# A change to a kernel

A Trainium2 kernel in raw Bass. Each change is traced through the code before it is run; then its result is given, and at the end why.

## The inputs

From the reference program:

~~~python
kernel_name = 'mk_dlrm_tower_d1_rec_r8_6a2ced'
~~~

The reference program's inputs, by name, type and shape:

~~~text
dense_ctx: float32 [2048, 16]
ids: int32 [2048, 39]
tbl_0: float32 [125000, 16]
tbl_1: float32 [125000, 16]
tbl_2: float32 [1250, 16]
tbl_3: float32 [12500, 16]
tbl_4: float32 [125000, 16]
tbl_5: float32 [12500, 16]
tbl_6: float32 [12500, 16]
tbl_7: float32 [125000, 16]
tbl_8: float32 [1250, 16]
tbl_9: float32 [125000, 16]
tbl_10: float32 [125000, 16]
tbl_11: float32 [1000, 16]
tbl_12: float32 [12500, 16]
tbl_13: float32 [12500, 16]
tbl_14: float32 [1000, 16]
tbl_15: float32 [1250, 16]
tbl_16: float32 [125000, 16]
tbl_17: float32 [125000, 16]
tbl_18: float32 [12500, 16]
tbl_19: float32 [1000, 16]
tbl_20: float32 [1000, 16]
tbl_21: float32 [12500, 16]
tbl_22: float32 [12500, 16]
tbl_23: float32 [125000, 16]
tbl_24: float32 [1000, 16]
tbl_25: float32 [12500, 16]
tbl_26: float32 [1250, 16]
tbl_27: float32 [1250, 16]
tbl_28: float32 [1250, 16]
tbl_29: float32 [125000, 16]
tbl_30: float32 [1000, 16]
tbl_31: float32 [1000, 16]
tbl_32: float32 [125000, 16]
tbl_33: float32 [125000, 16]
tbl_34: float32 [12500, 16]
tbl_35: float32 [125000, 16]
tbl_36: float32 [12500, 16]
tbl_37: float32 [12500, 16]
tbl_38: float32 [1250, 16]
W_top1: float32 [272, 512]
b_top1: float32 [512]
W_top2: float32 [512, 256]
b_top2: float32 [256]
W_top3: float32 [256, 1]
L0_rec_w0: float32 [39, 39, 128]
L0_rec_w1: float32 [39, 64, 128]
L0_rec_w2: float32 [39, 64, 128]
L0_rec_b0: float32 [128]
L0_rec_b1: float32 [128]
L0_rec_b2: float32 [128]
~~~

## The kernel

This version passes the check below. Lines that stand in the diff are not repeated here, as marked.

~~~python
from contextlib import ExitStack
import numpy as np
import concourse.bass as bass
from concourse import mybir
FIELDS, DIM, BATCH = 39, 16, 2048
SIZE = 128
KEPT = SIZE // 2
ROWS = 128
BLOCKS = BATCH // ROWS
HALF = DIM // 2 * ROWS
BLOCK_COLS = DIM * ROWS
BANK = 512
SHIFTS = FIELDS // 2 + 1
SHORT_0, LAST_0 = 3, 6
# ... lines 15 to 25 stand in the diff
    if t == (SHORT_0 if layer == 0 else SHORT_K):
        return 32 if layer == 0 else 64
    return 128
# ... lines 29 to 83 stand in the diff
    ALU, ACT, AX = mybir.AluOpType, mybir.ActivationFunctionType, mybir.AxisListType
    whole_list = [(l, t) for l in UNITS for t in range(UNITS[l]) if t not in SPLIT[l]]
    split_list = [(l, t) for l in UNITS for t in range(UNITS[l]) if t in SPLIT[l]]
    whole_0 = sum(l == 0 for l, t in whole_list)
    split_0 = sum(l == 0 for l, t in split_list)
    out_rows = out.rearrange("(a b) c -> a (b c)", b=ROWS)
    x0_dram = nc.dram_tensor("x0_dram", [BLOCKS, 2 * FIELDS, BLOCK_COLS], f32)
    with ExitStack() as ctx:
        def sb(name, shape, dtype=f32):
            return ctx.enter_context(nc.sbuf_tensor(name, shape, dtype))
        def sem(name):
# ... lines 95 to 105 stand in the diff
        w_whole = sb("w_whole", [128, len(whole_list), SIZE])
        w_hi = sb("w_hi", [128, len(split_list), SIZE], f32r)
# ... lines 108 to 114 stand in the diff
        top1_sb = sb("top1_sb", [128, 2, TOP1])
        top1c_sb = sb("top1c_sb", [CONTEXT, TOP1])
        top2_sb = sb("top2_sb", [128, TOP1 // 128, TOP2])
        top3_sb = sb("top3_sb", [128, TOP2 // 128])
        tb1_sb = sb("tb1_sb", [128, TOP1 // 128])
        tb2_sb = sb("tb2_sb", [128, TOP2 // 128])
        bias_sb = sb("bias_sb", [128, 3])
        h1 = sb("h1", [128, TOP1 // 128, ROWS])
        h2 = sb("h2", [128, TOP2 // 128, ROWS])
        y_sb = sb("y_sb", [1, ROWS])
        eye_sb = sb("eye_sb", [128, 128])
        acc = ctx.enter_context(nc.psum_tensor("acc", [128, 2, HALF], f32))
        turned = ctx.enter_context(nc.psum_tensor("turned", [128, 2, BANK], f32))
        top_a = ctx.enter_context(nc.psum_tensor("top_a", [128, TOP1 // 128, ROWS], f32))
        top_b = ctx.enter_context(nc.psum_tensor("top_b", [128, TOP1 // 128, ROWS], f32))
        raw = x0_rep[:, :, 0:SIZE]
        raw_direct = x0_rep[:, :, SIZE:2 * SIZE]
        raw_mirror = x0_rep[:, :, 2 * SIZE:3 * SIZE]
        SHORT_AT = slice(64, 96)
        pair_short = x0_rep[SHORT_AT, SHORT_K, :]
        consts_loaded = sem("consts_loaded")
        cin_weights_loaded = sem("cin_weights_loaded")
        pair_sums_ready = sem("pair_sums_ready")
        w_hi_ready = sem("w_hi_ready")
        weights_ready = sem("weights_ready")
        ids_loaded = sem("ids_loaded")
        gathered = sem("gathered")
        turned_ready = sem("turned_ready")
# ... lines 143 to 151 stand in the diff
        unit_done = sem("unit_done")
        phase_taken = sem("phase_taken")
        half_reduced = sem("half_reduced")
        sums_ready = sem("sums_ready")
        context_loaded = sem("context_loaded")
        x_taken = sem("x_taken")
        stack_ready = sem("stack_ready")
        top1_done, top2_done, top3_done = sem("top1_done"), sem("top2_done"), sem("top3_done")
        h1_ready, h2_ready, y_ready = sem("h1_ready"), sem("h2_ready"), sem("y_ready")
        y_stored = sem("y_stored")
        waited, gather_waited = sem("waited"), sem("gather_waited")
        N_CONSTS = 10
        N_CIN = 4
        TURNS = HALF // BANK
        block = ctx.enter_context(nc.Block())
        @block.sync
        def _(sp):
            for dst, src in ((raw_direct[:, 0:UNITS_0, :], w0), (raw_mirror[:, 0:UNITS_0, :], w0_mirror),
                             (w_whole[:, whole_0:, :], w12_whole),
                             (raw[:, split_0:len(split_list), :], w12_split)):
                sp.dma_start(dst, src).then_inc(cin_weights_loaded, 16)
            def pairs_from(j, half, field, outer, inner):
                base = x0_dram[bass.ds(j, 1), field:field + 1, half * HALF:(half + 1) * HALF]
                return bass.AP(base.tensor, base.offset, [[outer[0] * BLOCK_COLS, outer[1]],
                                                          [inner[0] * BLOCK_COLS, inner[1]], [1, HALF]])
            def load_pair_slot(j, half, item, before):
# ... lines 178 to 224 stand in the diff
            for dst, src in ((top1_sb[:], top1), (top1c_sb[:], top1_context), (top2_sb[:], top2),
                             (top3_sb[:], top3), (tb1_sb[:], top_bias1), (tb2_sb[:], top_bias2)):
                sp.dma_start(dst, src).then_inc(consts_loaded, 16)
            sp.dma_start(context_sb[:], context[0]).then_inc(context_loaded, 16)
# ... lines 229 to 247 stand in the diff
                                 ).then_inc(context_loaded, 16)
            with sp.Fori(0, BLOCKS - 1) as j:
                section_loads(j, LOOP)
            section_loads(BLOCKS - 1, LAST)
        @block.gpsimd
        def _(pool):
            def gather(j):
                pool.dma_start(ids_sb[:], ids[bass.ds(j * ROWS, ROWS), :]).then_inc(ids_loaded, 16)
                pool.wait_ge(ids_loaded, 16 * (j + 1))
                pool.sem_inc(gather_waited, 1)
                for f in range(FIELDS):
                    pool.indirect_dma_start(
                        out=emb[:, f * DIM:(f + 1) * DIM], out_offset=None, in_=tables[f],
                        in_offset=bass.IndirectOffsetOnAxis(ap=ids_sb[:, f:f + 1].bitcast(u32), axis=0),
                    ).then_inc(gathered, 16)
            gather(0)
            with pool.Fori(1, BLOCKS) as j:
                pool.wait_ge(gathered, 16 * FIELDS * j)
                pool.wait_ge(turned_ready, TURNS * j)
                gather(j)
        @block.vector
        def _(dve):
            dve.wait_ge(cin_weights_loaded, 16 * N_CIN)
            for t in range(UNITS_0):
                if (0, t) in whole_list:
                    to = w_whole[:, whole_list.index((0, t)), :]
                else:
                    to = raw[:, split_list.index((0, t)), :]
                nc.vector.tensor_tensor(to, raw_direct[:, t, :], raw_mirror[:, t, :],
                                        ALU.add).then_inc(pair_sums_ready, 1)
            dve.wait_ge(pair_sums_ready, UNITS_0)
            for k in range(len(split_list)):
                nc.vector.tensor_copy(w_hi[:, k, :], raw[:, k, :]).then_inc(w_hi_ready, 1)
            dve.wait_ge(w_hi_ready, len(split_list))
            for k, (l, t) in enumerate(split_list):
                at = SHORT_AT if (l, t) == (0, SHORT_0) else slice(0, rows_of(l, t))
                to = w_hi if (l, t) == (0, SHORT_0) else w_lo
# ... lines 285 to 295 stand in the diff
                    lo = prod_hi[64:128, ring, :]
                elif u.rows == 32:
                    at, lo = SHORT_AT, prod_hi[32:64, ring, :]
                nc.vector.tensor_tensor(lo, prod[at, section.p_slot(u), :], prod_hi[at, ring, :].bitcast(f32),
                                        ALU.subtract).then_inc(lo_ready, 1)
            def reduce_half(j, n, which, half, phase_no):
                src = (direct01, direct2)[which]
                dst = (sums, part_sums)[half]
                dve.wait_ge(phase_taken, phase_no)
                nc.vector.tensor_reduce(dst[:, which, :], src[:].rearrange("p (d b) -> p b d", b=ROWS),
                                        AX.X, ALU.add).then_inc(half_reduced, 1)
                if half == B:
                    dve.wait_ge(half_reduced, j * 4 + n)
# ... lines 309 to 363 stand in the diff
                if section is LOOP:
                    ev[(5, 6)] = [(j, 4, 1, B, phases + 5)]
                return ev
            with dve.Fori(0, BLOCKS - 1) as j:
# ... lines 368 to 374 stand in the diff
                n = j * TURNS + g
                act.wait_ge(turned_ready, n + 1)
                nc.scalar.copy(x0_sb[:, g * BANK:(g + 1) * BANK],
                               turned[0:2 * FIELDS, g, :]).then_inc(turned_taken, 1)
            def last_phase(section, ph):
                layer = section.phases[ph][0] if ph >= 0 else 1
# ... lines 381 to 388 stand in the diff
                    nc.scalar.activation(x[KEPT:128, :], z[kept, :], ACT.Relu,
                                         bias=b[kept, :]).then_inc(x_taken, 1)
            def take_results(section, ph, j):
                layer, z, b = last_phase(section, ph)
# ... lines 393 to 398 stand in the diff
            def top_relu1(j):
                act.wait_ge(top1_done, j + 1)
                for m in range(TOP1 // 128):
                    last = nc.scalar.activation(h1[:, m, :], top_a[:, m, :], ACT.Relu, bias=tb1_sb[:, m:m + 1])
                last.then_inc(h1_ready, 1)
            def top_relu2(j):
                act.wait_ge(top2_done, j + 1)
                for m in range(TOP2 // 128):
                    last = nc.scalar.activation(h2[:, m, :], top_b[:, m, :], ACT.Relu, bias=tb2_sb[:, m:m + 1])
                last.then_inc(h2_ready, 1)
            def store_y(j):
                act.wait_ge(top3_done, j + 1)
                nc.scalar.copy(y_sb[:], top_b[0:1, TOP2 // 128, :]).then_inc(y_ready, 1)
# ... lines 412 to 444 stand in the diff
                ev[(5, 17)] = [lambda: store_y(j)]
                section_scalar(j, LOOP, ev)
# ... lines 447 to 453 stand in the diff
            store_y(j)
            act.wait_ge(y_stored, 16 * BLOCKS)
        @block.tensor
        def _(pe):
            emb_by_dim = emb[:].rearrange("p (r q) -> p q r", q=DIM // 2)
            def turn(j, g, first=False):
                if g == 0:
                    pe.wait_ge(gathered, (j + 1) * (16 * FIELDS))
                if not first:
                    pe.wait_ge(turned_taken, j * TURNS + (g - 1))
                for q in range(4):
                    last = nc.tensor.transpose(turned[0:2 * FIELDS, g, q * ROWS:(q + 1) * ROWS],
                                               emb_by_dim[:, 4 * g + q, :], eye_sb[:])
                last.then_inc(turned_ready, 1)
            def top_layer1(j):
                pe.wait_ge(sums_ready, 2 * (j + 1))
                pe.wait_ge(context_loaded, 16 * (j + 1))
                for m in range(TOP1 // 128):
                    cols = slice(m * 128, (m + 1) * 128)
                    nc.tensor.matmul(top_a[:, m, :], top1_sb[:, 0, cols], sums[:, 0, :], start=True, stop=False)
                    nc.tensor.matmul(top_a[:, m, :], top1_sb[:, 1, cols], sums[:, 1, :], start=False, stop=False)
                    last = nc.tensor.matmul(top_a[:, m, :], top1c_sb[:, cols], context_sb[:],
                                            start=False, stop=True)
                last.then_inc(top1_done, 1)
            def top_layer2(j):
                pe.wait_ge(h1_ready, j + 1)
                for m in range(TOP2 // 128):
                    for k in range(TOP1 // 128):
                        last = nc.tensor.matmul(top_b[:, m, :], top2_sb[:, k, m * 128:(m + 1) * 128],
                                                h1[:, k, :], start=k == 0, stop=k == TOP1 // 128 - 1)
                last.then_inc(top2_done, 1)
            def top_layer3(j):
                pe.wait_ge(h2_ready, j + 1)
                for k in range(TOP2 // 128):
                    last = nc.tensor.matmul(top_b[0:1, TOP2 // 128, :], top3_sb[:, k:k + 1], h2[:, k, :],
# ... lines 489 to 503 stand in the diff
                                 64: [(w_hi, prod_hi, 128), (w_lo, prod_hi, 64)],
                                 32: [(w_hi, prod_hi, 96)]}[u.rows]
# ... lines 506 to 512 stand in the diff
                        for c in range(HALF // BANK):
                            cols = slice(c * BANK, (c + 1) * BANK)
                            last = nc.tensor.matmul(acc[:, slot, cols], w[0:rows, k, :], p[0:rows, ring, cols],
# ... lines 516 to 522 stand in the diff
                turn(0, g, first=True)
            pe.wait_ge(weights_ready, 1)
            section_matmuls(None, FIRST, {})
            with pe.Fori(0, BLOCKS - 1) as j:
                ev = {(0, g): [lambda g=g: turn(j + 1, g)] for g in range(TURNS)}
                ev[(5, 5)] = [lambda: top_layer1(j)]
                ev[(5, 9)] = [lambda: top_layer2(j)]
                ev[(5, 13)] = [lambda: top_layer3(j)]
                section_matmuls(j, LOOP, ev)
            j = BLOCKS - 1
            section_matmuls(j, LAST, {})
            top_layer1(j)
            top_layer2(j)
            top_layer3(j)
def pair_indices():
    none = FIELDS * FIELDS
    one = np.full((128, UNITS_0), none)
    other = one.copy()
    def put(row, t, i, shift):
        k = (i + shift) % FIELDS
        if i < FIELDS:
            one[row, t] = FIELDS * i + k
            if shift > 0:
                other[row, t] = FIELDS * k + i
    for t, first in FIRST_SHIFT.items():
        for row in range(128):
            put(row, t, row // 4, first + row % 4)
    for row in range(128):
        put(row, LAST_0, 32 + row % 8, row // 8)
    for row in range(96):
        put(row, SHORT_0, 32 + row % 32 // 4, 16 + row % 4)
    return one, other
def unit_weights(w, t):
    rows = w[first_field(t) * KEPT:first_field(t) * KEPT + rows_of(1, t)]
    return np.concatenate([rows, rows]) if t == SHORT_K else rows
def kernel(**inputs):
    import concourse.bacc as bacc
    from concourse.bass_utils import run_bass_kernel_spmd
    a = {name: np.asarray(value) for name, value in inputs.items()}
    one, other = pair_indices()
    flat0 = np.concatenate([a["L0_rec_w0"].reshape(FIELDS * FIELDS, SIZE), np.zeros((1, SIZE), np.float32)])
    w1 = a["L0_rec_w1"].reshape(FIELDS * KEPT, SIZE)
    w12 = {1: np.concatenate([w1[:, KEPT:], w1[:, :KEPT]], axis=1),
           2: a["L0_rec_w2"].reshape(FIELDS * KEPT, SIZE)}
    b1 = a["L0_rec_b1"]
    top1 = a["W_top1"]
    arrays = {
        "ids": a["ids"],
        **{f"tbl_{f}": a[f"tbl_{f}"] for f in range(FIELDS)},
        "w0": flat0[one],
        "w0_mirror": flat0[other],
        "w12_whole": np.stack([unit_weights(w12[l], t) for l in (1, 2) for t in range(UNITS_K)
                               if t not in SPLIT[l]], axis=1),
        "w12_split": np.stack([unit_weights(w12[l], t) for l in (1, 2) for t in range(UNITS_K)
                               if t in SPLIT[l]], axis=1),
        "bias0": a["L0_rec_b0"].reshape(SIZE, 1),
        "bias1": np.concatenate([b1[KEPT:], b1[:KEPT]]).reshape(SIZE, 1),
        "bias2": a["L0_rec_b2"].reshape(SIZE, 1),
        "top1": np.stack([np.concatenate([top1[KEPT:2 * KEPT], top1[:KEPT]]),
                          top1[2 * KEPT:4 * KEPT]], axis=1),
        "top1_context": top1[4 * KEPT:],
        "top2": a["W_top2"].reshape(TOP1 // 128, 128, TOP2).transpose(1, 0, 2),
        "top3": a["W_top3"].reshape(TOP2 // 128, 128).T,
        "top_bias1": a["b_top1"].reshape(TOP1 // 128, 128).T,
        "top_bias2": a["b_top2"].reshape(TOP2 // 128, 128).T,
        "context": a["dense_ctx"].reshape(BLOCKS, ROWS, CONTEXT).transpose(0, 2, 1),
        "eye": np.eye(128, dtype=np.float32),
    }
    arrays = {name: np.ascontiguousarray(x) for name, x in arrays.items()}
    nc = bacc.Bacc("TRN2", target_bir_lowering=False, num_devices=1)
    aps = {name: nc.dram_tensor(name, x.shape, mybir.dt.from_np(x.dtype), kind="ExternalInput").ap()
           for name, x in arrays.items()}
    out = nc.dram_tensor("y", (BATCH, 1), mybir.dt.float32, kind="ExternalOutput").ap()
    tables = [aps.pop(f"tbl_{f}") for f in range(FIELDS)]
    build(nc, aps.pop("ids"), tables, **aps, out=out)
    result = run_bass_kernel_spmd(nc, [arrays], core_ids=[0])
    return result.results[0]["y"]
~~~

## The check

Each version is built for the chip and then run in the instruction-level simulator with its race detector on. The run must end, and the outputs must be finite and agree with the reference within bounds. A version can fail by a data race, a semaphore race, a deadlock, NaN or inf, wrong values, a read of memory that it has not written, or a refusal by the build. The simulator fills memory that was never written with NaN and refuses most reads of bytes that still belong to an earlier tile.

## Change 1, to the kernel above

~~~diff
--- before.py
+++ after.py
@@ -15,11 +15,19 @@
 FIRST_SHIFT = {0: 0, 1: 4, 2: 8, 4: 12, 5: 16}
 SHORT_K = 10
 CONTEXT, TOP1, TOP2 = 16, 512, 256
-UNITS = {0: 7, 1: 20, 2: 20}
+SPLIT = {0: (SHORT_0,), 1: (0, 4, 7, SHORT_K, 13, 15, 18), 2: (0, 4, 7, SHORT_K, 13, 15, 18)}
+LOADS = [(0, 1), (2, 3), (4, 5), (6, 7), (8, 9), (SHORT_K,), (19,), (11, 12), (13, 14), (15, 16), (17, 18)]
+GROUPS = {0: [(0,), (1,), (2,), (4,), (5,), (SHORT_0,), (LAST_0,)]}
+for layer in (1, 2):
+    GROUPS[layer] = [group for load in LOADS
+                     for group in ([(t,) for t in load] if set(load) & set(SPLIT[layer]) else [load])]
+UNITS = {layer: sum(map(len, groups)) for layer, groups in GROUPS.items()}
 UNITS_0, UNITS_K = UNITS[0], UNITS[1]
-GROUPS = [(0, 1), (2, 3), (4, 5), (6, 7), (8, 9), (10,), (11, 12), (13, 14), (15, 16), (17, 18), (19,)]
-SPLIT = {0: (1, SHORT_0, 5), 1: (1, 4, 7, SHORT_K, 12, 14, 17), 2: (1, 4, 7, SHORT_K, 12, 14, 17)}
-P_RING, PART_RING, PAIR_RING = 4, 2, 4
+OWN_LAST, IN_X1 = LAST_0 + 1, 5
+PAIR_SLOT = {0: 0, 1: 1, 2: 2, 4: 3, SHORT_0: 0, LAST_0: 1, OWN_LAST: 2}
+RELOADED = {SHORT_0: 0, LAST_0: 1, OWN_LAST: 2}
+PAIR_SLOTS = 4
+P_RING, PART_RING = 6, 2
 LAG = 1
 KEPT_AT, RESULTS_AT = 3, 4
 def rows_of(layer, t):
@@ -29,55 +37,74 @@
 def first_field(t):
     return 2 * t - (t > SHORT_K)
 class Unit:
-    def __init__(self, layer, t, phase, n, s):
-        self.layer, self.t, self.phase, self.n = layer, t, phase, n
+    def __init__(self, layer, t, phase, i, n, s, g, place):
+        self.layer, self.t, self.phase = layer, t, phase
+        self.i, self.n, self.g = i, n, g
+        self.s = s
+        self.place = place
         self.rows = rows_of(layer, t)
         self.split = t in SPLIT[layer]
-        self.s = s
 class Section:
     def __init__(self, phases, last=False, first=False):
-        self.phases, self.units, self.first = phases, [], first
-        s = 0
+        self.phases, self.first = phases, first
+        self.units, self.groups = [], []
+        place = s = 0
         for ph, (layer, half) in enumerate(phases):
-            for t in range(UNITS[layer]):
-                self.units.append(Unit(layer, t, ph, len(self.units), s))
-                s += self.units[-1].split
+            i = 0
+            for group in GROUPS[layer]:
+                made = []
+                for t in group:
+                    made.append(Unit(layer, t, ph, i, len(self.units), s, len(self.groups), place))
+                    self.units.append(made[-1])
+                    i, s, place = i + 1, s + made[-1].split, place + 1
+                self.groups.append(made)
+            place += place % 2
         self.splits = s
-        passed = 0 if last else -len(self.units) % P_RING
-        self.passed_at = [len(self.units) * (i + 1) // (passed + 1) for i in range(passed)]
-        self.s_shift = 0 if last else s
-        self.tail = [Unit(1, t, -1, t - UNITS_K, sum(x < t for x in SPLIT[1]) - len(SPLIT[1]))
-                     for t in range(UNITS_K)]
-    def at(self, phase, t):
-        return next(u.n for u in self.units if u.phase == phase and u.t == t)
+        self.place_shift = 0 if last else -place % P_RING
+        self.s_shift = 0 if last else -s % PART_RING
+        self.tail = []
+        if not first:
+            last_1 = Section([(1, A)], first=True)
+            for u in last_1.units:
+                self.tail.append(Unit(1, u.t, -1, u.i, u.n - len(last_1.units), u.s - last_1.splits,
+                                      u.g - len(last_1.groups), u.place - len(last_1.units)))
+    def unit(self, phase, t):
+        return next(u for u in self.units if u.phase == phase and u.t == t)
+    def begins(self, phase):
+        u = next(u for u in self.units if u.phase == phase)
+        return u.n, u.g
+    def ends(self, phase):
+        return 0 if phase < 0 else max(u.n for u in self.units if u.phase == phase) + 1
     def needs_last_phase(self, phase):
         if phase == 0:
             return False
         layer, half = self.phases[phase]
         return self.phases[phase - 1] == (layer - 1, half)
     def p_slot(self, u):
-        return (u.n + sum(u.n >= x for x in self.passed_at)) % P_RING
+        return (u.place + (self.place_shift if u.n >= 0 else 0)) % P_RING
     def part_slot(self, u):
-        return u.s % PART_RING if u.n < 0 else (u.s - self.s_shift) % PART_RING
+        return (u.s + (self.s_shift if u.n >= 0 else 0)) % PART_RING
     def before(self, u, slot, chosen):
-        known = ([] if self.first else self.tail) + self.units
-        same = [x for x in known if x.n < u.n and chosen(x) and slot(x) == slot(u)]
+        same = [x for x in self.tail + self.units if x.n < u.n and chosen(x) and slot(x) == slot(u)]
         return same[-1] if same else None
 A, B = 0, 1
 FIRST = Section([(0, A), (1, A)], first=True)
 LOOP = Section([(0, B), (2, A), (1, B), (0, A), (2, B), (1, A)])
 LAST = Section([(0, B), (2, A), (1, B), (2, B)], last=True)
-def counts_before(section, j):
-    if section is FIRST:
-        return 0, 0, 0
-    return (j * len(LOOP.units) + len(FIRST.units), j * LOOP.splits + FIRST.splits,
-            j * len(LOOP.phases) + len(FIRST.phases))
+assert LOOP.place_shift == 0 and LOOP.s_shift == 0, "the loop's sections must begin alike"
+class Counts:
+    def __init__(self, section, j):
+        def so_far(of):
+            return 0 if section is FIRST else j * of(LOOP) + of(FIRST)
+        self.units = so_far(lambda x: len(x.units))
+        self.groups = so_far(lambda x: len(x.groups))
+        self.splits = so_far(lambda x: x.splits)
+        self.phases = so_far(lambda x: len(x.phases))
+        self.kept = so_far(lambda x: sum(layer < 2 for layer, _ in x.phases))
 def halves_before(section, phase, j):
     if section is FIRST:
         return 0
     return j * 2 + (1 if section.phases[phase][1] == B else 2)
-def kept_before(section, j):
-    return 0 if section is FIRST else j * sum(layer < 2 for layer, _ in LOOP.phases) + len(FIRST.phases)
 def build(nc, ids, tables, w0, w0_mirror, w12_whole, w12_split, bias0, bias1, bias2,
           top1, top1_context, top2, top3, top_bias1, top_bias2, context, eye, out):
     f32, f32r, i32, u32 = mybir.dt.float32, mybir.dt.float32r, mybir.dt.int32, mybir.dt.uint32
@@ -95,11 +122,12 @@
             return ctx.enter_context(nc.semaphore(name))
         x0_rep = sb("x0_rep", [128, UNITS_K, HALF])
         pair_rep = sb("pair_rep", [128, HALF])
-        pair_shift = sb("pair_shift", [128, PAIR_RING, HALF])
+        pair_shift = sb("pair_shift", [128, PAIR_SLOTS, HALF])
         x1 = sb("x1", [128, HALF])
         x2 = sb("x2", [128, HALF])
         direct01 = sb("direct01", [128, HALF])
         direct2 = sb("direct2", [128, HALF])
+        x0_sb = direct2[0:2 * FIELDS, :]
         prod = sb("prod", [128, P_RING, HALF])
         prod_hi = sb("prod_hi", [128, PART_RING, HALF], f32r)
         prod_lo = sb("prod_lo", [128, PART_RING, HALF], f32r)
@@ -108,7 +136,6 @@
         w_lo = sb("w_lo", [128, len(split_list), SIZE], f32r)
         ids_sb = sb("ids_sb", [ROWS, FIELDS], i32)
         emb = sb("emb", [ROWS, FIELDS * DIM])
-        x0_sb = sb("x0_sb", [2 * FIELDS, HALF])
         sums = sb("sums", [128, 2, ROWS])
         part_sums = sb("part_sums", [128, 2, ROWS])
         context_sb = sb("context_sb", [CONTEXT, ROWS])
@@ -143,9 +170,10 @@
         turned_taken = sem("turned_taken")
         x0_stored = sem("x0_stored")
         pair_rep_loaded = sem("pair_rep_loaded")
-        shift_loaded = [sem(f"shift_loaded{r}") for r in range(PAIR_RING)]
+        shift_loaded = [sem(f"shift_loaded{r}") for r in range(PAIR_SLOTS)]
+        pair_x1_loaded = sem("pair_x1_loaded")
         pair_short_loaded = sem("pair_short_loaded")
-        x0_rep_loaded = [sem(f"x0_rep_loaded{g}") for g in range(len(GROUPS))]
+        x0_rep_loaded = [sem(f"x0_rep_loaded{g}") for g in range(len(LOADS))]
         prod_ready = sem("prod_ready")
         hi_ready = sem("hi_ready")
         lo_ready = sem("lo_ready")
@@ -178,47 +206,47 @@
                 if before is not None:
                     sp.wait_ge(prod_ready, before)
                     sp.sem_inc(waited, 1)
-                slot = pair_shift[:, item % PAIR_RING, :]
+                slot = x1[:] if item == IN_X1 else pair_shift[:, PAIR_SLOT[item], :]
+                loaded = pair_x1_loaded if item == IN_X1 else shift_loaded[PAIR_SLOT[item]]
                 if item in FIRST_SHIFT:
                     src = pairs_from(j, half, FIRST_SHIFT[item], (1, 32), (1, 4))
                 elif item == SHORT_0:
-                    slot, src = pair_shift[SHORT_AT, item % PAIR_RING, :], pairs_from(j, half, 48, (1, 8), (1, 4))
+                    slot, src = slot[SHORT_AT], pairs_from(j, half, 48, (1, 8), (1, 4))
                 elif item == LAST_0:
                     src = pairs_from(j, half, 32, (1, 16), (1, 8))
                 else:
                     src = pairs_from(j, half, 32, (0, 16), (1, 8))
-                sp.dma_start(slot, src).then_inc(shift_loaded[item % PAIR_RING], 16)
+                sp.dma_start(slot, src).then_inc(loaded, 16)
             def load_x0_rep(j, half, g, before):
                 if before is not None:
                     sp.wait_ge(prod_ready, before)
                     sp.sem_inc(waited, 1)
-                t = GROUPS[g][0]
+                t, n = LOADS[g][0], len(LOADS[g])
                 for r in range(rows_of(1, t) // KEPT):
-                    sp.dma_start(x0_rep[r * KEPT:(r + 1) * KEPT, t:t + len(GROUPS[g]), :],
-                                 pairs_from(j, half, first_field(t) + r, (0, KEPT), (2, len(GROUPS[g])))
+                    sp.dma_start(x0_rep[r * KEPT:(r + 1) * KEPT, t:t + n, :],
+                                 pairs_from(j, half, first_field(t) + r, (0, KEPT), (2, n))
                                  ).then_inc(x0_rep_loaded[g], 16)
             def store_x0(j):
                 sp.wait_ge(turned_taken, TURNS * (j + 1))
                 sp.sem_inc(waited, 1)
                 for copy in (0, 1):
                     to = x0_dram[bass.ds(j, 1), copy * FIELDS:(copy + 1) * FIELDS, :]
-                    sp.dma_start(to.rearrange("a f (h n) -> (a f h) n", h=2), x0_sb[:]).then_inc(x0_stored, 16)
+                    sp.dma_start(to.rearrange("a f (h n) -> (a f h) n", h=2), x0_sb).then_inc(x0_stored, 16)
                 sp.wait_ge(x0_stored, 32 * (j + 1))
                 sp.sem_inc(waited, 1)
             def load_layer0(j, half, section, phase, section_j):
-                units = counts_before(section, section_j)[0]
-                at = section.at(phase, 0)
-                before = None if section is FIRST else units + at - UNITS_K
+                groups, begin = Counts(section, section_j).groups, section.begins(phase)[1]
+                before = None if section is FIRST else groups + begin - min(len(GROUPS[1]), len(GROUPS[2]))
                 if before is not None:
                     sp.wait_ge(prod_ready, before)
                     sp.sem_inc(waited, 1)
                 sp.dma_start(pair_rep[:], pairs_from(j, half, 0, (1, 32), (0, 4))).then_inc(pair_rep_loaded, 16)
-                for item in range(3):
+                for item in (0, 1, 2, 4):
                     load_pair_slot(j, half, item, None)
                 sp.dma_start(pair_short, pairs_from(j, half, 32, (1, 8), (0, 4))).then_inc(pair_short_loaded, 16)
-                load_pair_slot(j, half, SHORT_0, None)
-                for item in range(PAIR_RING, UNITS_0 + 1):
-                    load_pair_slot(j, half, item, units + at + item - PAIR_RING + 1)
+                load_pair_slot(j, half, IN_X1, None if section is FIRST else groups + begin)
+                for item, user in RELOADED.items():
+                    load_pair_slot(j, half, item, groups + section.unit(phase, user).g + 1)
             for dst, src in ((eye_sb[:], eye), (bias_sb[:, 0:1], bias0), (bias_sb[:, 1:2], bias1),
                              (bias_sb[:, 2:3], bias2)):
                 sp.dma_start(dst, src).then_inc(consts_loaded, 16)
@@ -229,19 +257,19 @@
             store_x0(0)
             sp.wait_ge(weights_ready, 1)
             load_layer0(0, A, FIRST, 0, None)
-            for g in range(len(GROUPS)):
+            for g in range(len(LOADS)):
                 load_x0_rep(0, A, g, None)
             def section_loads(j, section):
-                units = counts_before(section, j)[0]
+                groups = Counts(section, j).groups
                 load_layer0(j, B, section, 0, j)
                 if section is LOOP:
                     store_x0(j + 1)
-                for g, group in enumerate(GROUPS):
-                    load_x0_rep(j, B, g, units + section.at(1, group[-1]) + 1)
+                for g, load in enumerate(LOADS):
+                    load_x0_rep(j, B, g, groups + section.unit(1, load[-1]).g + 1)
                 if section is LOOP:
                     load_layer0(j + 1, A, section, 3, j)
-                    for g, group in enumerate(GROUPS):
-                        load_x0_rep(j + 1, A, g, units + section.at(4, group[-1]) + 1)
+                    for g, load in enumerate(LOADS):
+                        load_x0_rep(j + 1, A, g, groups + section.unit(4, load[-1]).g + 1)
                     sp.wait_ge(top1_done, j + 1)
                     sp.sem_inc(waited, 1)
                     sp.dma_start(context_sb[:], context[bass.ds(j + 1, 1)].rearrange("a p n -> (a p) n")
@@ -285,11 +313,11 @@
                 last = nc.vector.tensor_tensor(to[at, k, :], raw[at, k, :], w_hi[at, k, :].bitcast(f32),
                                                ALU.subtract)
             last.then_inc(weights_ready, 1)
-            def low_part(section, u, units, splits):
+            def low_part(section, u, before):
                 if (old := section.before(u, section.part_slot, lambda x: x.split)) is not None:
-                    dve.wait_ge(unit_done, units + old.n + 1)
-                dve.wait_ge(prod_ready, units + u.n + 1)
-                dve.wait_ge(hi_ready, splits + u.s + 1)
+                    dve.wait_ge(unit_done, before.units + old.n + 1)
+                dve.wait_ge(prod_ready, before.groups + u.g + 1)
+                dve.wait_ge(hi_ready, before.splits + u.s + 1)
                 ring = section.part_slot(u)
                 at, lo = slice(0, u.rows), prod_lo[:, ring, :]
                 if u.rows == 64:
@@ -309,55 +337,70 @@
                     nc.vector.tensor_tensor(sums[:, which, :], sums[:, which, :],
                                             part_sums[:, which, :], ALU.add).then_inc(sums_ready, 1)
             def section_products(j, section, events):
-                units, splits, phases = counts_before(section, j)
+                before = Counts(section, j)
                 waiting = []
-                for u in section.units:
-                    if u.t == 0 and u.layer > 0:
+                for group in section.groups:
+                    u, n = group[0], len(group)
+                    first_slot = section.p_slot(u)
+                    to = prod[:, first_slot:first_slot + n, :]
+                    no = halves_before(section, u.phase, j)
+                    if u.i == 0 and section.needs_last_phase(u.phase):
+                        while waiting:
+                            low_part(section, waiting.pop(0), before)
+                    if u.i == 0 and u.layer > 0:
                         half = section.phases[u.phase][1]
                         source = next((p for p in reversed(range(u.phase))
                                        if section.phases[p] == (u.layer - 1, half)), -1)
                         kept = sum(section.phases[p][0] < 2 for p in range(source + 1))
-                        dve.wait_ge(x_taken, kept_before(section, j) + kept)
-                    at = slice(0, u.rows)
+                        dve.wait_ge(x_taken, before.kept + kept)
                     if u.layer == 0:
-                        no = halves_before(section, u.phase, j)
-                        if u.t == 0:
+                        if u.i == 0:
                             dve.wait_ge(pair_rep_loaded, (no + 1) * 16)
-                        items = (LAST_0, LAST_0 + 1) if u.t == LAST_0 else (u.t,)
-                        for item in items:
-                            dve.wait_ge(shift_loaded[item % PAIR_RING], (no * 2 + item // PAIR_RING + 1) * 16)
-                        in0, in1 = pair_rep[:], pair_shift[:, u.t % PAIR_RING, :]
-                        if u.t == SHORT_0:
+                        for item in (LAST_0, OWN_LAST) if u.t == LAST_0 else [x.t for x in group]:
+                            if item == IN_X1:
+                                dve.wait_ge(pair_x1_loaded, (no + 1) * 16)
+                                continue
+                            slot = PAIR_SLOT[item]
+                            loads = list(PAIR_SLOT.values()).count(slot)
+                            dve.wait_ge(shift_loaded[slot], (no * loads + (item in RELOADED) + 1) * 16)
+                        slot = PAIR_SLOT.get(u.t, 0)
+                        shifted = pair_shift[:, slot:slot + n, :]
+                        own = pair_rep[:].unsqueeze(1).to_broadcast([128, n, HALF])
+                        if u.t == IN_X1:
+                            shifted = x1[:].unsqueeze(1)
+                        elif u.t == SHORT_0:
                             dve.wait_ge(pair_short_loaded, (no + 1) * 16)
-                            at = SHORT_AT
-                            in0, in1 = pair_short, pair_shift[at, u.t % PAIR_RING, :]
+                            to, own, shifted = to[SHORT_AT, 0, :], pair_short, shifted[SHORT_AT, 0, :]
                         elif u.t == LAST_0:
-                            in0 = pair_shift[:, (LAST_0 + 1) % PAIR_RING, :]
+                            own = pair_shift[:, PAIR_SLOT[OWN_LAST]:PAIR_SLOT[OWN_LAST] + 1, :]
+                        operands = own, shifted
                     else:
                         if u.layer == 1:
-                            g = next(g for g, group in enumerate(GROUPS) if u.t in group)
-                            if u.t == GROUPS[g][0]:
-                                no = halves_before(section, u.phase, j)
-                                dve.wait_ge(x0_rep_loaded[g], (no + 1) * (16 * (u.rows // KEPT)))
-                        in0, in1 = (x1, x2)[u.layer - 1][at, :], x0_rep[at, u.t, :]
-                    old = section.before(u, section.p_slot, lambda x: True)
-                    if old is not None:
-                        if old.split:
-                            dve.wait_ge(lo_ready, splits + old.s + 1)
-                        else:
-                            dve.wait_ge(unit_done, units + old.n + 1)
-                    nc.vector.tensor_tensor(prod[at, section.p_slot(u), :], in0, in1,
-                                            ALU.mult).then_inc(prod_ready, 1)
-                    if u.split:
-                        waiting.append(u)
-                    if waiting and waiting[0].n == u.n - LAG:
-                        low_part(section, waiting.pop(0), units, splits)
-                    for args in events.get((u.phase, u.t), ()):
-                        reduce_half(*args)
-                assert not waiting
+                            g = next(g for g, load in enumerate(LOADS) if u.t in load)
+                            dve.wait_ge(x0_rep_loaded[g], (no + 1) * (16 * (u.rows // KEPT)))
+                        at = slice(0, u.rows)
+                        to = to[at]
+                        x = (x1, x2)[u.layer - 1][at, :].unsqueeze(1).to_broadcast([u.rows, n, HALF])
+                        operands = x, x0_rep[at, u.t:u.t + n, :]
+                    olds = [section.before(x, section.p_slot, lambda x: True) for x in group]
+                    whole = [x.n for x in olds if x is not None and not x.split]
+                    split = [x.s for x in olds if x is not None and x.split]
+                    if whole:
+                        dve.wait_ge(unit_done, before.units + max(whole) + 1)
+                    if split:
+                        dve.wait_ge(lo_ready, before.splits + max(split) + 1)
+                    nc.vector.tensor_tensor(to, *operands, ALU.mult).then_inc(prod_ready, 1)
+                    while waiting and waiting[0].g <= u.g - LAG:
+                        low_part(section, waiting.pop(0), before)
+                    waiting += [x for x in group if x.split]
+                    for x in group:
+                        for args in events.get((x.phase, x.i), ()):
+                            reduce_half(*args)
+                for u in waiting:
+                    low_part(section, u, before)
             section_products(None, FIRST, {})
             def loop_events(j, section):
-                phases = counts_before(section, j)[2]
+                phases = Counts(section, j).phases
                 ev = {(0, 6): [(j, 1, 0, A, phases)],
                       (2, 6): [(j, 2, 1, A, phases + 2)],
                       (3, 6): [(j, 3, 0, B, phases + 3)]}
@@ -368,7 +411,7 @@
                 section_products(j, LOOP, loop_events(j, LOOP))
             j = BLOCKS - 1
             section_products(j, LAST, loop_events(j, LAST))
-            reduce_half(j, 4, 1, B, counts_before(LAST, j)[2] + 4)
+            reduce_half(j, 4, 1, B, Counts(LAST, j).phases + 4)
         @block.scalar
         def _(act):
             def take_turned(j, g):
@@ -381,8 +424,7 @@
                 return layer, acc[:, ph % 2, :], bias_sb[:, layer:layer + 1]
             def take_kept(section, ph, units):
                 layer, z, b = last_phase(section, ph)
-                end = section.at(ph, UNITS[layer] - 1) + 1 if ph >= 0 else 0
-                act.wait_ge(unit_done, units + end)
+                act.wait_ge(unit_done, units + section.ends(ph))
                 if layer < 2:
                     x, kept = ((x1, slice(0, KEPT)), (x2, slice(KEPT, 128)))[layer]
                     nc.scalar.activation(x[0:KEPT, :], z[kept, :], ACT.Relu, bias=b[kept, :])
@@ -393,6 +435,8 @@
                 if layer == 0 and section is not FIRST:
                     n = 1 if section.phases[ph][1] == B else 3
                     act.wait_ge(half_reduced, j * 4 + n)
+                if layer == 2 and section is LOOP:
+                    act.wait_ge(x0_stored, 32 * (j + 2))
                 at = (slice(KEPT, 128), slice(0, KEPT), slice(0, 128))[layer]
                 to = direct2 if layer == 2 else direct01
                 nc.scalar.activation(to[at, :], z[at, :], ACT.Relu, bias=b[at, :]).then_inc(phase_taken, 1)
@@ -412,33 +456,33 @@
                 act.wait_ge(y_ready, j + 1)
                 act.dma_start(out_rows[bass.ds(j, 1), :], y_sb[:]).then_inc(y_stored, 16)
             def section_scalar(j, section, events):
-                units, splits, phases = counts_before(section, j)
+                before = Counts(section, j)
+                units = before.units
                 for u in section.units:
-                    if u.t == 0 and section.needs_last_phase(u.phase):
+                    if u.i == 0 and section.needs_last_phase(u.phase):
                         take_kept(section, u.phase - 1, units)
                         take_results(section, u.phase - 1, j)
                     if u.split:
                         if (old := section.before(u, section.part_slot, lambda x: x.split)) is not None:
                             act.wait_ge(unit_done, units + old.n + 1)
-                        act.wait_ge(prod_ready, units + u.n + 1)
+                        act.wait_ge(prod_ready, before.groups + u.g + 1)
                         hi, p = prod_hi[:, section.part_slot(u), :], prod[:, section.p_slot(u), :]
                         at = SHORT_AT if u.rows == 32 else slice(0, u.rows)
                         nc.scalar.copy(hi[at, :], p[at, :]).then_inc(hi_ready, 1)
                         if u.rows == 32:
                             nc.scalar.copy(hi[0:32, :], p[at, :]).then_inc(stack_ready, 1)
                     if not section.needs_last_phase(u.phase) and not (section is FIRST and u.phase == 0):
-                        if u.t == KEPT_AT:
+                        if u.i == KEPT_AT:
                             take_kept(section, u.phase - 1, units)
-                        if u.t == RESULTS_AT:
+                        if u.i == RESULTS_AT:
                             take_results(section, u.phase - 1, j)
-                    for step in events.get((u.phase, u.t), ()):
+                    for step in events.get((u.phase, u.i), ()):
                         step()
             act.wait_ge(consts_loaded, 16 * N_CONSTS)
             for g in range(TURNS):
                 take_turned(0, g)
             section_scalar(None, FIRST, {})
             with act.Fori(0, BLOCKS - 1) as j:
-                act.wait_ge(x0_stored, 32 * (j + 1))
                 ev = {(0, 5 + g): [lambda g=g: take_turned(j + 1, g)] for g in range(TURNS)}
                 ev[(5, 10)] = [lambda: top_relu1(j)]
                 ev[(5, 14)] = [lambda: top_relu2(j)]
@@ -447,7 +491,7 @@
                 act.wait_ge(y_stored, 16 * (j + 1))
             j = BLOCKS - 1
             section_scalar(j, LAST, {})
-            take_kept(LAST, 3, counts_before(LAST, j)[0])
+            take_kept(LAST, 3, Counts(LAST, j).units)
             take_results(LAST, 3, j)
             top_relu1(j)
             top_relu2(j)
@@ -489,15 +533,15 @@
                                             start=k == 0, stop=k == TOP2 // 128 - 1)
                 last.then_inc(top3_done, 1)
             def section_matmuls(j, section, events):
-                units, splits, phases = counts_before(section, j)
+                before = Counts(section, j)
                 for u in section.units:
-                    if u.t == 0 and not (section is FIRST):
-                        pe.wait_ge(phase_taken, phases + (u.phase - 1))
-                    first, last_unit = u.t == 0, u.t == UNITS[u.layer] - 1
+                    first, last_unit = u.i == 0, u.i == UNITS[u.layer] - 1
+                    if first and section is not FIRST:
+                        pe.wait_ge(phase_taken, before.phases + (u.phase - 1))
                     slot = u.phase % 2
                     if u.split:
                         k = split_list.index((u.layer, u.t))
-                        pe.wait_ge(lo_ready, splits + u.s + 1)
+                        pe.wait_ge(lo_ready, before.splits + u.s + 1)
                         if u.rows == 32:
                             pe.wait_ge(stack_ready, halves_before(section, u.phase, j) + 1)
                         steps = {128: [(w_hi, prod_hi, 128), (w_hi, prod_lo, 128), (w_lo, prod_hi, 128)],
@@ -506,7 +550,7 @@
                         ring = section.part_slot(u)
                     else:
                         k = whole_list.index((u.layer, u.t))
-                        pe.wait_ge(prod_ready, units + u.n + 1)
+                        pe.wait_ge(prod_ready, before.groups + u.g + 1)
                         steps = [(w_whole, prod, 128)]
                         ring = section.p_slot(u)
                     for i, (w, p, rows) in enumerate(steps):
@@ -516,7 +560,7 @@
                                                     start=first and i == 0,
                                                     stop=last_unit and i == len(steps) - 1)
                     last.then_inc(unit_done, 1)
-                    for step in events.get((u.phase, u.t), ()):
+                    for step in events.get((u.phase, u.i), ()):
                         step()
             pe.wait_ge(consts_loaded, 16 * N_CONSTS)
             for g in range(TURNS):
~~~

### Trace

**1. Hunks in order.**
- Constants: `SPLIT` shrinks layer 0 to `(SHORT_0,)`. `LOADS` has 11 loads. `GROUPS` makes one product per group. `PAIR_SLOT`, `RELOADED` and `IN_X1 = 5` are new, and `P_RING` goes from 4 to 6.
- `Section` gains groups, places, padding to even places and a rebuilt `tail`. `Counts` replaces the tuples.
- Buffers: `x0_sb` becomes `direct2[0:78]`, and `x1` also receives shift item 5.
- Semaphores: `pair_x1_loaded` is added, and `prod_ready` now counts groups.
- SP: new waits and slots. DVE: grouped products and a different low-part delay. ACT: the `x0_stored` wait moves. PE: `i` replaces `t` as position.

**2. Space.** Bytes per partition:
- `x0_rep` 81920, `pair_rep` 4096, `pair_shift` 16384, and `x1`, `x2`, `direct01`, `direct2` 16384 together.
- `prod` 24576, `prod_hi` plus `prod_lo` 16384.
- 15 of 47 units are split, so `w_whole` is 32*512 = 16384 and `w_hi` plus `w_lo` 15360.
- `ids_sb` plus `emb` 2652; `sums`, `part_sums`, `context_sb` 2560.
- `top1_sb`, `top1c_sb`, `top2_sb` 10240; four small ones 44; `h1`, `h2`, `y_sb`, `eye_sb` 4096.

The sum is 211080. The Trainium skill's SBUF page gives about 208 KiB usable, 212992 bytes. About 1.9 KB remains, and rounding of the few small tensors costs well under that.

**3. Groups and places.** Layers 1 and 2 have groups 0,1,(2,3),4,5,6,7,(8,9),10,19,(11,12),13,…,18: 17 groups, 20 units. Layer 0 has 7 groups, padded to 8 places.
- `FIRST` reaches place 28, so its shift is 2 and its layer 1 starts at slot 4.
- `LOOP` spans 8+20+20+8+20+20 = 96, and 96 % 6 = 0; its splits total 30, which is even. Both assert terms are 0.
- Tail places -20..-1 start at slot 4, as do `LOOP` places 76..95. Tail `s` -7 gives part slot 1, and so do 23 (`LOOP`) and 1 (`FIRST`).
- Every pair starts at an even place in an even ring, so `prod[:, first_slot:first_slot + n, :]` never runs past six slots.

**4. Pair slots.** Slot 0 gets items 0 and 3, slot 1 gets 1 and 6, slot 2 gets 2 and 7, slot 3 only 4. The wait `(no * loads + (item in RELOADED) + 1) * 16` gives, for half 0, 16 then 32 on slot 0 and 16 on slot 3; for half 1, 48, 64 and 32. A reload waits for `section.unit(phase, user).g + 1`, whose product had waited for the first load, so two loads of one slot are never in flight together. The next half's early loads wait for `groups + begin - 17`. After `FIRST` that is 24-17 = 7, exactly layer 0's products.

**5. Can the DMA into `x1` hit live data?** Its readers are layer-1 products. The load waits for `groups + begin`, meaning every product before the phase, including the preceding layer-1 phase. DVE waits `pair_x1_loaded` at `(no + 1) * 16`. ACT overwrites `x1` only after `act.wait_ge(unit_done, units + section.ends(ph))`, which includes the unit that multiplied from it. Both directions are ordered.

**6. Does `x0_sb` inside `direct2` collide?** The top-of-loop `x0_stored` wait is gone. Previous contents in loop trip j≥1 are the (2,B) results, read by `reduce_half` n=4 at (5,6). Half B then executes `dve.wait_ge(half_reduced, j * 4 + n)`, so later DVE products follow the completed read. `take_turned` g=0 runs at (0,5). That unit is `SHORT_0`, which is split, so ACT has first met `wait_ge(prod_ready, before.groups + u.g + 1)`. The read is therefore finished.

The earlier store is finished too. For j=0, SP waited for `x0_stored` 32 before the pair loads that feed the products ACT waits for. For later j, ACT itself waited in the preceding trip. The next writer of `direct2`, layer 2 at phase 2, waits `32 * (j + 2)`, which is `store_x0(j+1)`. `LAST` has no turn, and the last trip's wait reached 32*16. Between (2,A) and (2,B), the layer-0 wait for `j * 4 + 3` covers the n=2 reduction.

**7. Ring reuse.** Whole predecessors wait `unit_done` and split ones wait `lo_ready`; a mixed group does both. Does `SHORT_0`'s second ACT copy, which signals only `stack_ready`, still read its slot at reuse? In `LOOP` it sits at place 5 and the slot returns at place 11, in group (2,3) of phase 1. Before that product, `low_part` for t=0 has run (after t=1's product) and waited for t=0's `hi_ready`. That copy follows the stack copy on ACT, a strict FIFO engine per the Trainium skill's tensor-engine page. In `FIRST` the slot is 1 and the same group takes it, with the same order.

**8. Deadlock from the delayed low part.** Unit 18, split, is last in layers 1 and 2. Its low part is normally issued after the next phase's first product. In `LOOP` that product needs an `x` taken from an earlier phase: phase 2 needs `kept` 1, phase 4 needs 2, phase 5 needs 3, each taken in the phase before. Where the immediate predecessor is needed (`FIRST` phase 1, `LAST` phase 3), the `while waiting` loop drains it before `x_taken`. The end of a section drains as well.

In phase 5, PE blocks after unit 5 for `sums_ready`. DVE reaches event (5,6) because position 6's predecessor is unit 0, waiting only for `lo_ready`, and ACT position 4 needs only the prior phase's units. PE then blocks after 9 until ACT position 10 (unit t=10): its product's predecessor is place 4, and its part-ring predecessor t=4 has been multiplied. After 13, ACT position 14 (t=13) needs place 8 and part predecessor t=7, both done. `x0_stored` comes from phase-0 turns, ahead of ACT's phase-2 wait. No cycle appears.

**9. Loads and events.** Loads follow the product order, and each one in `section_loads` waits for the product of `load[-1]` in the preceding layer-2 phase. Unit 10 loads rows 0:64, leaving `pair_short` at 64:96. `x0_rep_loaded` is met at 32 per half, or 16 for unit 10. `reduce_half` at (0,6) waits for results taken at position 4, earlier in ACT's program.

**10. Operands and weights.** Grouped operands are `[rows, n, 1024]` with a zero-step broadcast, all starting at partition 0; the short case starts at 64 throughout. `whole_list` and `split_list` match the host's stacks: 6 plus 26 whole, 1 plus 14 split. `start` falls on each phase's first unit. Moving layer-0 units 1 and 5 to plain fp32 loses no precision. `w_lo` for the short unit is never read.

**11. Weighing.** No fault was found. The riskiest new access is ACT's write of turned x0 into `direct2`. It is closed by the split unit's `prod_ready` wait at (0,5) and by `act.wait_ge(x0_stored, 32 * (j + 2))`. The narrow SBUF margin is the remaining doubt. The forecast is a pass.

Verdict before the run: it passes the check (chance of passing: 85 in 100).

### Result

The version passed the check.

## Why change 1 passed

A near version deadlocked:

~~~text
DeadlockException: Deadlock detected!
simulate(): machine quiescent with 20 timeline(s) still parked — deadlock:
  Core 0: PE waits for DVE, DVE waits for ACT, ACT waits for PE.
  The program has branches, so an instruction said to be still to come may never run.
  Core 0: PE is stuck at I-3221 (Matmult, kernel.py:542): lo_ready (Sem129) is 47
~~~

From that version to this one (the hunks that bear on the fault; 8 others are left out):

~~~diff
--- before.py
+++ after.py
@@ -337,4 +345,7 @@
                     to = prod[:, first_slot:first_slot + n, :]
                     no = halves_before(section, u.phase, j)
+                    if u.i == 0 and section.needs_last_phase(u.phase):
+                        while waiting:
+                            low_part(section, waiting.pop(0), before)
                     if u.i == 0 and u.layer > 0:
                         half = section.phases[u.phase][1]
~~~

A layer-2 phase of `LAST` can follow directly on the layer-1 phase whose results it multiplies. `LOADS` puts unit 18 last in layer 1, `SPLIT` makes it a split unit, and `while waiting and waiting[0].g <= u.g - LAG` issues its low part only after the next group's product. At phase 3 of `LAST`, that product waits on `x_taken`. ACT raises `x_taken` only after `act.wait_ge(unit_done, units + section.ends(ph))`, and PE needs `lo_ready` for unit 18 first.

The near version has that delay without the drain. The cycle is then PE on DVE, DVE on ACT, ACT on PE, as the message says. Its `lo_ready (Sem129) is 47` is likely the cut-off start of 472: 8 splits in `FIRST`, 15 trips of 30, then 14 in `LAST` before unit 18. Taken as 47, it would be trip 1, phase 2, where `x1` comes from an earlier phase.

This version adds `if u.i == 0 and section.needs_last_phase(u.phase):` with `low_part(section, waiting.pop(0), before)` before the wait, so the low part comes first. The rule comes from the code and the message: in-order work must not be queued behind a wait that depends on it. In the starting kernel, the last layer-1 split unit was 17, so its low part followed unit 18's product within the phase.

On a chip. No chip run of this version is shown, and a pass in the simulator leaves that open.

The trace in hindsight. The forecast was right. Step 8 decided it: it named `LAST` phase 3 and the drain, which the near run confirms. Recounted: 211080 bytes, 17 groups, 96 places, 30 splits per trip, step 4's waits and step 8's ring predecessors all hold.

Step 6 is too wide in "the layer-0 wait for `j * 4 + 3` covers the n=2 reduction". `LAST` has no layer-0 phase between (2,A) and (2,B). There DVE's own `dve.wait_ge(half_reduced, j * 4 + n)` at (3,6), n=3, precedes the later products that the final `unit_done` wait needs, so it stays ordered.

The pass settles step 2's doubt that the build might run out of space. No step rests on left-out lines.

To carry over. When deferred work on one engine is allowed to cross a phase boundary, check each phase that consumes the directly preceding phase's result, the last section included, and see that the deferred work is issued before the wait on that result.
